# A change to a kernel

A Trainium2 kernel in raw Bass. Each change is traced through the code before it is run; then its result is given, and at the end why.

## The inputs

From the reference program:

~~~python
kernel_name = 'mk_recurrent_d1_jaxref_r8_101bc4'
_drawn_inputs = setup_inputs
def setup_inputs(seed: int=0):
    np.random.seed(seed)
    _w = jnp.asarray
    def _L0_attn_setup():
        import math
        import jax, jax.numpy as jnp
        import numpy as np
        B, N, D, H = (8, 128, 256, 16)
        d = D // H
        key = jax.random.key(seed)
        ks = jax.random.split(key, 4)
        scale = 1.0 / math.sqrt(D)
        x = jax.random.normal(ks[0], (B, N, D), dtype=jnp.float32)
        Wq = jax.random.normal(ks[1], (D, D), dtype=jnp.float32) * scale
        Wk = jax.random.normal(ks[2], (D, D), dtype=jnp.float32) * scale
        Wv = jax.random.normal(ks[3], (D, D), dtype=jnp.float32) * scale
        bq = jnp.zeros((D,), dtype=jnp.float32)
        bk = jnp.zeros((D,), dtype=jnp.float32)
        bv = jnp.zeros((D,), dtype=jnp.float32)
        return {'x': x, 'Wq': Wq, 'bq': bq, 'Wk': Wk, 'bk': bk, 'Wv': Wv, 'bv': bv}
    _L0_attn_in = _L0_attn_setup()
    def _L0_ffn_setup():
        import jax, jax.numpy as jnp
        import numpy as np
        E, H, I = (8, 256, 512)
        TOP_K = 1
        B, S = (1, 256)
        key = jax.random.key(seed)
        ks = jax.random.split(key, 7)
        std = 0.02
        return {'hidden_states': jax.random.normal(ks[0], (B, S, H), dtype=jnp.float32), 'router_w': jax.random.normal(ks[1], (E, H), dtype=jnp.float32) * std, 'gate_up_proj': jax.random.normal(ks[2], (E, H, 2 * I), dtype=jnp.float32) * std, 'down_proj': jax.random.normal(ks[3], (E, I, H), dtype=jnp.float32) * std, 'shared_gate_w': jax.random.normal(ks[4], (H, I), dtype=jnp.float32) * std, 'shared_up_w': jax.random.normal(ks[5], (H, I), dtype=jnp.float32) * std, 'shared_down_w': jax.random.normal(ks[6], (I, H), dtype=jnp.float32) * std}
    _L0_ffn_in = _L0_ffn_setup()
    _d = {'L0_attn_x': _L0_attn_in['x'], 'L0_attn_Wq': _L0_attn_in['Wq'], 'L0_attn_bq': _L0_attn_in['bq'], 'L0_attn_Wk': _L0_attn_in['Wk'], 'L0_attn_bk': _L0_attn_in['bk'], 'L0_attn_Wv': _L0_attn_in['Wv'], 'L0_attn_bv': _L0_attn_in['bv'], 'L0_ffn_router_w': _L0_ffn_in['router_w'], 'L0_ffn_gate_up_proj': _L0_ffn_in['gate_up_proj'], 'L0_ffn_down_proj': _L0_ffn_in['down_proj'], 'L0_ffn_shared_gate_w': _L0_ffn_in['shared_gate_w'], 'L0_ffn_shared_up_w': _L0_ffn_in['shared_up_w'], 'L0_ffn_shared_down_w': _L0_ffn_in['shared_down_w']}
    _x0 = _d['L0_attn_x']
    _d['L0_attn_x'] = jax.random.normal(jax.random.fold_in(jax.random.key(seed), 1), (16, 256, 256), dtype=_x0.dtype)
    del _x0
    return _d
def setup_inputs(seed=0):
    import zlib
    import numpy as np
    out = dict(_drawn_inputs(seed))
    spreads = {'L0_attn_bq': (0.0, 0.8), 'L0_attn_bk': (0.0, 0.8), 'L0_attn_bv': (0.0, 0.8)}
    factors = {'L0_attn_Wq': 8.0,
     'L0_attn_Wk': 8.0,
     'L0_attn_Wv': 8.0,
     'L0_ffn_router_w': 8.0,
     'L0_ffn_gate_up_proj': 8.0,
     'L0_ffn_down_proj': 8.0,
     'L0_ffn_shared_gate_w': 4.722,
     'L0_ffn_shared_up_w': 4.683,
     'L0_ffn_shared_down_w': 4.657}
    for name, (base, spread) in spreads.items():
        noise = np.random.default_rng([zlib.crc32(name.encode()), seed]).standard_normal(out[name].shape)
        drawn = base * np.exp(spread * noise) if base else spread * noise
        out[name] = jnp.asarray(drawn.astype(out[name].dtype))
    for name, factor in factors.items():
        out[name] = (out[name] * factor).astype(out[name].dtype)
    return out
~~~

## The kernel

This version passes the check below. Parts that the changes do not touch are left out, as marked.

~~~python
from contextlib import ExitStack
import concourse.bass as bass
from concourse import mybir
F32, F32R, I32 = mybir.dt.float32, mybir.dt.float32r, mybir.dt.int32
ACT = mybir.ActivationFunctionType
ALU = mybir.AluOpType
AX = mybir.AxisListType
P = 128
B, N, D, H = 16, 256, 256, 16
DH = D // H
T = B * N
TT = T // P
KD = D // P
E, F = 8, 512
KF = F // P
SLOTS = TT + E - 1
UH = 8
UNITS = B * H // UH
UW = UH * N
RING = 4
EPS = 1e-5
SPLIT_ROWS = 3 * DH
MROW = 64
PAIRS = B // 2
ZT = 3
AHEAD = 5
GT = 8
SBUF_END = 229344
def wait(eng, sem, value):
    if not isinstance(value, int) or value > 0:
        eng.wait_ge(sem, value)
def build(nc, x, wq, wk, wv, bq, bk, bv, rw, wgu, wdn, wsg, wsu, wsd, out):
    ctx = ExitStack()
    with ctx:
        at = [16512]
        def sb(name, shape, dt=F32):
            n = 4
            for k in shape[1:]:
                n *= k
            t = nc.alloc_sbuf_tensor_at(name, shape, dt, offset=at[0])
            at[0] += (n + 31) // 32 * 32
            assert at[0] <= SBUF_END, (name, at[0])
            return t
        def sem(name):
            return ctx.enter_context(nc.semaphore(name))
        xn_d = nc.dram_tensor("xn_d", [T, D], F32, kind="Internal").ap()
        xs_d = nc.dram_tensor("xs_d", [SLOTS * P, D], F32, kind="Internal").ap()
        ys_d = nc.dram_tensor("ys_d", [SLOTS * P, D], F32, kind="Internal").ap()
        s_d = nc.dram_tensor("s_d", [T, D], F32, kind="Internal").ap()
        qk_d = nc.dram_tensor("qk_d", [UNITS, 2, 2, P, N], F32, kind="Internal").ap()
# ... lines 51 to 56 left out
        SG = late[:, 0:KD * 2 * F].rearrange("p (k f) -> p k f", k=KD)
        SD = late[:, KD * 2 * F:].rearrange("p (k f) -> p k f", k=KF)
        PT = late[:, 0:2048].rearrange("p (k c) -> p k c", k=2)
        xst = late[:, 2048:3072].rearrange("p (s j c) -> p s j c", s=2, j=2)
        wg_at = at[0]
        WG = sb("WG", [P, E, KD, 2 * F])
        WD = sb("WD", [P, E, KF, D])
# ... lines 64 to 66 left out
        xnr = sb("xnr", [P, GT, D])
        xT0 = sb("xT0", [P, 4, KD, P])
        zero = sb("zero", [P, ZT, D])
        stats = sb("stats", [P, TT, 6])
# ... lines 71 to 86 left out
        before = sb("before", [P, P])
# ... lines 88 to 95 left out
        QP = [sb(f"QP{w}", [P, UW], F32R) for w in range(RING)]
        KP = [sb(f"KP{w}", [P, UW], F32R) for w in range(RING)]
        stag = sb("stag", [P, 2, 2, N], F32R)
        xa = sb("xa", [P, 2, 2, D])
        xT = sb("xT", [P, 2, KD, N])
        V = sb("V", [P, 2, 2, H, 2 * DH])
        WQKV = sb("WQKV", [P, 3, KD, D])
        RW = sb("RW", [P, KD, E])
        bqk = sb("bqk", [P, 2, 2])
        bvb = sb("bvb", [P, D])
        OTs = sb("OTs", [P, 2, N])
# ... lines 107 to 113 left out
        xin = sb("xin", [P, 2, D])
        xTf = sb("xTf", [P, 2, KD, P])
        sgb = sb("sgb", [P, 2, F])
        hb = sb("hb", [P, 2, F])
# ... lines 118 to 126 left out
        ps = ctx.enter_context(nc.psum_tensor("ps", [P, 8, 512], F32))
        SA = [ps[:, a, :].rearrange("p (h k) -> p h k", k=N) for a in range(3)]
        PROJ, ST, PV, TRN = 3, 4, 6, 7
        SC = 8
# ... lines 131 to 140 left out
        xt_ready, xt_copied = sem("xt_ready"), sem("xt_copied")
        qk_ready, qk_hi, qk_lo = sem("qk_ready"), sem("qk_hi"), sem("qk_lo")
        qk_out = [sem(f"qk_out{w}") for w in range(RING)]
        packed = [sem(f"packed{w}") for w in range(RING)]
# ... lines 145 to 164 left out
        def groups(eng, body):
            body(0)
            with eng.Fori(1, TT // GT) as i:
                body(i)
        def pairs(eng, body):
            body(0)
            with eng.Fori(1, PAIRS - 2) as i:
                body(i)
            body(PAIRS - 2)
            body(PAIRS - 1)
        def count(i, w, per=1, extra=0):
            return i * (RING * per) + (w * per + extra)
        def exists(i, w, ahead):
            return not isinstance(i, int) or RING * i + w + ahead < UNITS
        def slot_use(i, w):
            return w % RING, i + (w // RING + 1)
        FIRST_SHARED, TURNS = SLOTS, SLOTS + TT
        def turns(body):
            def kind(q):
                return "routed" if 0 <= q < FIRST_SHARED else "shared" if FIRST_SHARED <= q < TURNS else None
            def flat(q0, q1):
                for q in range(q0, q1):
                    body(q // 2, q % 2, kind(q), kind(q - 1), kind(q + 1), kind(q + 2))
            def loop(q0, q1):
                assert (q1 - q0) % 2 == 0
                same = (kind(q0),) * 4
                with body.engine.Fori(q0 // 2, q0 // 2 + (q1 - q0) // 2) as i:
                    body(i, q0 % 2, *same)
                    body(i + q0 % 2, 1 - q0 % 2, *same)
# ... lines 194 to 198 left out
        def q_of(h, p):
            return h * 2 + p
        def before_turn(h, p):
            return (h, 0) if p else (h - 1, 1)
        def shared_use(h, p):
            return h - ((SLOTS + 1 - p) // 2 - 1)
        @block.sync
        def _(sp):
# ... lines 207 to 209 left out
            for a, w in enumerate((wq, wk, wv)):
                sp.dma_start(WQKV[:, a, :, :], w.rearrange("(k p) c -> p k c", p=P)).then_inc(const_in, 16)
            sp.dma_start(RW[:, :, :], rw.rearrange("(k p) e -> p k e", p=P)).then_inc(const_in, 16)
            for a, w in enumerate((bq, bk)):
                sp.dma_start(bqk[:, a, :], w).then_inc(const_in, 16)
            sp.dma_start(bvb[:, :], bv.broadcast_to([P, D])).then_inc(const_in, 16)
            def store_xn(i):
                for hf in range(2):
                    sp.wait_ge(xn_ready, i * GT + (hf + 1) * GT // 2)
                    sp.dma_start(xn_d[bass.ds(i * (GT * P) + hf * P * GT // 2, P * GT // 2), :]
                                 .rearrange("(t p) c -> p t c", p=P),
                                 xnr[:, hf * GT // 2:(hf + 1) * GT // 2, :]).then_inc(xn_out[hf], 16)
            groups(sp, store_xn)
            for hf in range(2):
                sp.wait_ge(xn_out[hf], 16 * (TT // GT))
            def rows(b, parity, dst, done):
                sp.dma_start(dst[:, parity, :, :], xn_d[bass.ds(b * N, N), :].rearrange("(j p) c -> p j c", p=P))\
                  .then_inc(done[parity], 16)
            def store_qk(i, w):
                s, _ = slot_use(i, w)
                sp.wait_ge(qk_hi, count(i, w, 1, 1))
                sp.wait_ge(qk_lo, count(i, w, 1, 1))
                sp.dma_start(qk_d[bass.ds(count(i, w), 1), :, :, :, :].rearrange("u a l p t -> p (u a l) t"),
                             stag[:, :, :, :].rearrange("p a l t -> p (a l) t").bitcast(F32)).then_inc(qk_out[s], 16)
            def pack(i, w):
                s, use = slot_use(i, w)
                u, stored, used = count(i, w), use * 16, count(i, w, 4, -4 * (RING - 1))
                if not isinstance(i, int):
                    used, stored = sp.to_reg(used), sp.to_reg(stored)
                wait(sp, pv_done, used)
                sp.wait_ge(qk_out[s], stored)
                def part(a, l0, l1):
                    return qk_d[bass.ds(u, 1), a, l0:l1, :, :].rearrange("u l (d h) t -> (u l d) (h t)", h=UH)
                sp.dma_start(QP[s][0:2 * DH, :].bitcast(F32), part(0, 0, 2)).then_inc(packed[s], 16)
                sp.dma_start(QP[s][2 * DH:3 * DH, :].bitcast(F32), part(0, 0, 1)).then_inc(packed[s], 16)
                sp.dma_start(KP[s][0:DH, :].bitcast(F32), part(1, 0, 1)).then_inc(packed[s], 16)
                sp.dma_start(KP[s][DH:3 * DH, :].bitcast(F32), part(1, 0, 2)).then_inc(packed[s], 16)
            def max_rows(i, w):
                s, _ = slot_use(i, w)
                sp.wait_ge(m_hi, count(i, w, 1, 1))
                sp.wait_ge(m_lo, count(i, w, 1, 1))
                for l in range(2):
                    sp.dma_start(QP[s][MROW + l:MROW + l + 1, :].bitcast(F32).rearrange("o (r q) -> o r q", q=P),
                                 mm[:, l, :].bitcast(F32)).then_inc(m_in[s], 16)
# ... lines 254 to 258 left out
            rows(2, 0, xst, xst_in)
            for w in range(AHEAD):
                store_qk(0, w)
                if w < 3:
                    pack(0, w)
                if w == 2:
                    for s in range(SLOTS // ZT):
                        sp.dma_start(xs_d[s * ZT * P:(s + 1) * ZT * P, :].rearrange("(t p) c -> p t c", p=P),
                                     zero[:, :, :]).then_inc(zero_out, 16)
            max_rows(0, 0)
            def step(i, w):
                m, b = w % 2, i * 2 + w // 2
                if exists(i, w, 3):
                    pack(i, w + 3)
                if m == 0 and exists(i, w, 6):
                    sp.wait_ge(xt_ready, b + 2)
                    rows(b + 3, (w // 2 + 1) % 2, xst, xst_in)
                if exists(i, w, 4) and not (isinstance(i, int) and RING * i + w == 0):
                    store_qk(i, w + 4)
                if exists(i, w, 1):
                    max_rows(i, w + 1)
                if m == 0:
                    wait(sp, s_added, count(i, w, 1, 0))
                    if not (isinstance(i, int) and RING * i + w == 0):
                        store_s(b - 1)
                    if exists(i, w, 2):
                        rows(b + 1, (w // 2 + 1) % 2, xa, xa_in)
            def store_s(b):
                sp.dma_start(s_d[bass.ds(b * N, N), :].rearrange("(j p) c -> p j c", p=P), sst[:, :, :])\
                  .then_inc(s_out, 16)
            def body(i):
                for w in range(RING):
                    step(i, w)
            pairs(sp, body)
            for j in range(2):
                sp.wait_ge(scattered[j], 16 * B)
            def load_in(h, p, kind):
                row = q_of(h, p) * P if kind == "routed" else q_of(h, p) * P - FIRST_SHARED * P
                src = xs_d if kind == "routed" else xn_d
                sp.dma_start(xin[:, p, :], src[bass.ds(row, P), :]).then_inc(xin_in[p], 16)
            sp.wait_ge(s_reduced, SC * UNITS)
            sp.wait_ge(pv_done, 4 * UNITS)
            load_in(0, 0, "routed")
            load_in(0, 1, "routed")
            sp.wait_ge(s_added, UNITS)
# ... lines 304 to 330 left out
        def _(pool):
# ... lines 332 to 359 left out
            def load_expert(e):
                pool.dma_start(WG[:, bass.ds(e, 1), :, :], wgu[bass.ds(e, 1)].rearrange("o (k p) f -> p (o k) f", p=P))\
                    .then_inc(wg_in, 16)
                pool.dma_start(WD[:, bass.ds(e, 1), :, :], wdn[bass.ds(e, 1)].rearrange("o (k p) c -> p (o k) c", p=P))\
                    .then_inc(wg_in, 16)
            def scatter(i, w):
                b, par = i * 2 + w // 2, (w // 2) % 2
                pool.wait_ge(xa_in[par], i * 16 + 16)
                for j in range(2):
                    wait(pool, scattered[j], b * 16)
                    g.tensor_copy(idx2[:, j:j + 1], dest[:, bass.ds(b * 2 + j, 1)]).then_inc(xr_ready, 1)
                    g.tensor_tensor(xr[:, j, :], xa[:, par, j, :],
                                    score[:, bass.ds(b * 2 + j, 1)].to_broadcast([P, D]), ALU.mult).then_inc(xr_ready, 1)
                pool.wait_ge(xr_ready, b * 4 + 4)
# ... lines 374 to 377 left out
            def add_xn(i, w):
                m, par = w % 2, (w // 2) % 2
                pool.wait_ge(normed, count(i, w, 1, 1))
                cols = slice(P * m, P * m + P)
                g.tensor_tensor(sst[:, :, cols], sst[:, :, cols], xa[:, par, :, cols], ALU.add).then_inc(s_added, 1)
            def body(i):
                for w in range(RING):
                    if w % 2 == 0:
                        scatter(i, w)
                    if not (isinstance(i, int) and i == 0 and w == 0):
                        add_xn(i, w - 1)
                    if w == 1:
                        load_expert(i)
            pairs(pool, body)
            add_xn(PAIRS, -1)
            def turn(h, p, kind, last, nxt, after):
                q, (h1, p1) = q_of(h, p), before_turn(h, p)
                if kind == "shared":
                    if isinstance(q, int) and q == FIRST_SHARED:
                        for k in range(2):
                            pool.wait_ge(y_out[k], 16 * ((SLOTS + 1 - k) // 2))
# ... lines 399 to 405 left out
                if last == "shared":
# ... lines 407 to 411 left out
                    wait(pool, o_out[p1], use * 16 - 16)
                    g.tensor_tensor(ob[:, p1, :], o1[:, p1, :], xl[:, p1, :], ALU.add).then_inc(o_done, 1)
            turn.engine = pool
            turns(turn)
        @block.scalar
        def _(act):
            a_ = nc.scalar
            act.wait_ge(var_done, 1)
            a_.activation(root[:, :], var[:, :], ACT.Sqrt).then_inc(root_done, 1)
            def copy_t(i):
                for j in range(GT):
                    act.wait_ge(tr_ready, i * GT + j + 1)
                    wait(act, lg_ready, i * GT + j - 3)
                    a_.activation(xT0[:, j % 4, :, :].rearrange("p k c -> p (k c)"), ps[:, j % 4, 0:N], ACT.Copy)\
                      .then_inc(tr_copied, 1)
            groups(act, copy_t)
            act.wait_ge(neg_max, 1)
            a_.activation(score[:, :], tmp[:, :], ACT.Exp, scale=-1.0).then_inc(exp_max, 1)
            def xt_copy(b, par):
                act.wait_ge(xt_ready, b + 1)
                a_.activation(xT[:, par, :, :].rearrange("p k c -> p (k c)"), ps[:, TRN, :], ACT.Copy)\
                  .then_inc(xt_copied, 1)
            def hi_parts(i, w):
                act.wait_ge(qk_ready, count(i, w, 1, 1))
                if not (isinstance(i, int) and RING * i + w == 0):
                    s, use = slot_use(i, w - 1) if w % RING else (RING - 1, i + w // RING)
                    act.wait_ge(qk_out[s], use * 16)
                for a in range(2):
                    ins = a_.activation(stag[:, a, 0, :], ps[:, PROJ, a * N:(a + 1) * N], ACT.Identity,
                                        bias=bqk[:, a, w % 2:w % 2 + 1])
                ins.then_inc(qk_hi, 1)
            def max_hi(i, w):
                act.wait_ge(mt_ready, count(i, w, 1, 1))
                if not (isinstance(i, int) and RING * i + w == 0):
                    s, use = slot_use(i, w - 1) if w % RING else (RING - 1, i + w // RING)
                    act.wait_ge(m_in[s], use * 32)
                a_.mul(mm[:, 0, :], ps[0:16, TRN, 0:P], -1.0).then_inc(m_hi, 1)
            act.wait_ge(const_in, 16 * 7)
            xt_copy(0, 0)
            hi_parts(0, 0)
            xt_copy(1, 1)
            hi_parts(0, 1)
            hi_parts(0, 2)
            hi_parts(0, 3)
            xt_copy(2, 0)
            hi_parts(0, 4)
            max_hi(0, 0)
            def exps(i, w, c):
                gr, kt, hp = c // 4, c // 2 % 2, c % 2
                act.wait_ge(st_ready, count(i, w, 8, c + 1))
                if hp == 0:
                    wait(act, pv_done, count(i, w, 4, 2 * gr + kt - 1))
                a_.activation(PT[:, kt, hp * 512:hp * 512 + 512], ps[:, ST + c % 2, :], ACT.Exp,
                              scale=DH ** -0.5).then_inc(exp_done, 1)
            def o_copy(i, w, gr):
                act.wait_ge(pv_done, count(i, w, 4, 2 * gr + 2))
                wait(act, ot_ready, count(i, w, 1, 0))
                a_.activation(OTs[:, gr, :], ps[:, PV, 0:N], ACT.Copy).then_inc(o_copied, 1)
            def step(i, w):
                exps(i, w, 0)
                if exists(i, w, 4) and not (isinstance(i, int) and RING * i + w == 0):
                    hi_parts(i, w + 4)
                for c in range(1, 5):
                    exps(i, w, c)
                if exists(i, w, 1):
                    max_hi(i, w + 1)
                exps(i, w, 5)
                o_copy(i, w, 0)
                exps(i, w, 6)
                exps(i, w, 7)
                if w % 2 == 1 and exists(i, w, 5):
                    xt_copy(i * 2 + (w // 2 + 3), (w // 2 + 1) % 2)
                o_copy(i, w, 1)
            def body(i):
                for w in range(RING):
                    step(i, w)
            pairs(act, body)
            def xf_copy(h, p):
                q = q_of(h, p)
                act.wait_ge(xf_ready, q + 1)
                wait(act, up_ready, q - 1)
                a_.activation(xTf[:, p, :, :].rearrange("p k c -> p (k c)"), ps[:, 5, 0:D], ACT.Copy)\
                  .then_inc(xf_copied, 1)
            xf_copy(0, 0)
            def turn(h, p, kind, last, nxt, after):
                q, (h1, p1) = q_of(h, p), before_turn(h, p)
                if kind:
                    act.wait_ge(gate_ready, q + 1)
                    wait(act, h_done, q - 1)
                    a_.activation(sgb[:, p, :], ps[:, 2 * p, :], ACT.Silu).then_inc(silu_done, 1)
                if nxt:
                    xf_copy(*((h, 1) if p == 0 else (h + 1, 0)))
                if last == "shared":
                    act.wait_ge(y_copied, q)
                    a_.activation(gz[:, p1, :], yb[:, p1, :], ACT.Silu).then_inc(z_silu, 1)
            turn.engine = act
            turns(turn)
        @block.vector
        def _(dve):
            v = nc.vector
            done = [0]
            def chain(ins):
                done[0] += 1
                ins.then_inc(link, 1)
                dve.wait_ge(link, done[0])
# ... lines 517 to 524 left out
            v.tensor_copy(mean[:, :], mv[:, :, 0])
            v.tensor_scalar(var[:, :], mv[:, :, 1], EPS, None, ALU.add).then_inc(var_done, 1)
            dve.wait_ge(root_done, 1)
            chain(v.reciprocal(rstd[:, :], root[:, :]))
            chain(v.tensor_tensor(tmp[:, :], rstd[:, :], rstd[:, :], ALU.mult))
            chain(v.tensor_tensor(tmp[:, :], tmp[:, :], var[:, :], ALU.mult))
            chain(v.tensor_scalar(tmp[:, :], tmp[:, :], -0.5, 1.5, ALU.mult, ALU.add))
            chain(v.tensor_tensor(rstd[:, :], rstd[:, :], tmp[:, :], ALU.mult))
            def normalise(i):
                for j in range(GT):
                    t = i * GT + j
                    wait(dve, tr_ready, t - (GT - 1))
                    if j % (GT // 2) == 0:
                        wait(dve, xn_out[2 * j // GT], i * 16)
                    v.tensor_scalar(xnr[:, j, :], x_all[:, bass.ds(t, 1), :], mean[:, bass.ds(t, 1)],
                                    rstd[:, bass.ds(t, 1)], ALU.subtract, ALU.mult).then_inc(xn_ready, 1)
            groups(dve, normalise)
            dve.wait_ge(pool_const, 8)
# ... lines 543 to 555 left out
            dve.wait_ge(exp_max, 1)
            chain(v.tensor_scalar(score[:, :], score[:, :], 1.0, None, ALU.add))
            chain(v.reciprocal(score[:, :], score[:, :]))
            dve.wait_ge(rank_ready, 1)
            chain(v.tensor_copy(cand[:, :, :].rearrange("p t e -> p (t e)"), ps[:, ST + 1, 0:TT * E]))
            chain(v.memset(lg[:, :, 0], 1.0))
            for e in range(E):
                ins = v.tensor_tensor_scan(incl[:, :, e], lg[:, :, 0], cand[:, :, e], 0.0, ALU.mult, ALU.add)
            chain(ins)
            chain(v.tensor_tensor(steps[:, :, :], incl[:, TT - 1, :].rearrange("p (e o) -> p e o", o=1)
                                  .to_broadcast([P, E, TT]), steps[:, :, :], ALU.is_gt))
            chain(v.reduce_sum(nt[:, :], steps[:, :, :], AX.X))
            chain(v.tensor_tensor_scan(tend[:, :], lg[:, 0:E, 0], nt[:, :], 0.0, ALU.mult, ALU.add))
            chain(v.tensor_tensor(base[:, :], tend[:, :], nt[:, :], ALU.subtract))
            chain(v.tensor_scalar(base[:, :], base[:, :], float(P), None, ALU.mult))
            chain(v.tensor_tensor(incl[:, :, :], incl[:, :, :], cand[:, :, :], ALU.subtract))
            chain(v.tensor_tensor(incl[:, :, :], incl[:, :, :], base[:, :].rearrange("p (o e) -> p o e", o=1)
                                  .to_broadcast([P, TT, E]), ALU.add))
            chain(v.tensor_tensor(incl[:, :, :].rearrange("p t e -> p (t e)"),
                                  incl[:, :, :].rearrange("p t e -> p (t e)"), ps[:, ST, 0:TT * E], ALU.add))
            chain(v.tensor_tensor(incl[:, :, :], incl[:, :, :], oh[:, :, :], ALU.mult))
            chain(v.reduce_sum(destf[:, :], incl[:, :, :], AX.X))
            chain(v.tensor_copy(dest[:, :], destf[:, :]))
            chain(v.tensor_tensor(slot_f[:, :, :], slot_f[:, :, :], tend[:, :].rearrange("p (o e) -> p o e", o=1)
                                  .to_broadcast([P, SLOTS + 1, E]), ALU.is_ge))
            chain(v.reduce_sum(eidf[:, :], slot_f[:, :, :], AX.X))
            chain(v.tensor_scalar(eidf[:, :], eidf[:, :], float(E - 1), None, ALU.min))
            v.tensor_copy(eid[0:1, :], eidf[0:1, :]).then_inc(routed, 1)
            def lo_parts(i, w):
                dve.wait_ge(qk_hi, count(i, w, 1, 1))
                for a in range(2):
                    ins = v.scalar_tensor_tensor(stag[:, a, 1, :], ps[:, PROJ, a * N:(a + 1) * N],
                                                 bqk[:, a, w % 2:w % 2 + 1], stag[:, a, 0, :].bitcast(F32),
                                                 ALU.add, ALU.subtract)
                ins.then_inc(qk_lo, 1)
            def v_copy(n_done, par, j):
                dve.wait_ge(v_ready, n_done)
                v.tensor_tensor(V[:, par, j, :, 0:DH], ps[:, PROJ, 0:D].rearrange("p (h d) -> p h d", d=DH),
                                bvb[:, :].rearrange("p (h d) -> p h d", d=DH), ALU.add).then_inc(v_copied, 1)
            def reduce_chunk(i, w, c):
                j, hp = c // 4, c % 4
                dve.wait_ge(s_ready, count(i, w, SC, c + 1))
                v.reduce_max(mx[:, w % 2, 2 * hp:2 * hp + 2, j], SA[c % 3], AX.X).then_inc(s_reduced, 1)
            def max_lo(i, w):
                dve.wait_ge(m_hi, count(i, w, 1, 1))
                v.scalar_tensor_tensor(mm[:, 1, :], ps[0:16, TRN, 0:P], -1.0, mm[:, 0, :].bitcast(F32),
                                       ALU.mult, ALU.subtract).then_inc(m_lo, 1)
            def norm(i, w):
                dve.wait_ge(ot_ready, count(i, w, 1, 1))
                o = ps[:, TRN, :].rearrange("p (g j h c) -> p g j h c", g=2, j=2, h=4)
                v.reciprocal(rden[:, :], ps[:, TRN, :].rearrange("p (r c) -> p r c", c=2 * DH)[:, :, DH])\
                 .then_inc(inv_done, 1)
                dve.wait_ge(inv_done, count(i, w, 1, 1))
                if w % 2 == 0:
                    wait(dve, s_out, (i * 2 + w // 2) * 16)
                inv = rden[:, :].rearrange("p (g j h o) -> p g j h o", g=2, j=2, h=4)
                for gr in range(2):
                    col = P * (w % 2) + 4 * DH * gr
                    ins = v.tensor_tensor(sst[:, :, col:col + 4 * DH].rearrange("p j (h d) -> p j h d", d=DH),
                                          o[:, gr, :, :, 0:DH], inv[:, gr, :, :, :].to_broadcast([P, 2, 4, DH]), ALU.mult)
                ins.then_inc(normed, 1)
            for w in range(4):
                lo_parts(0, w)
            dve.wait_ge(pads_set, 3 * RING + 1)
            v_copy(1, 0, 0)
            v_copy(2, 0, 1)
            lo_parts(0, 4)
            for c in range(SC):
                reduce_chunk(0, 0, c)
            max_lo(0, 0)
            for c in range(SC):
                reduce_chunk(0, 1, c)
            def step(i, w):
                first = isinstance(i, int) and RING * i + w == 0
                def ahead(c):
                    if exists(i, w, 2):
                        reduce_chunk(i, w + 2, c)
                ahead(0)
                if exists(i, w, 4) and not first:
                    lo_parts(i, w + 4)
                ahead(1)
                if not first:
                    norm(i, w - 1)
                ahead(2)
                ahead(3)
                if exists(i, w, 1):
                    max_lo(i, w + 1)
                ahead(4)
                ahead(5)
                if exists(i, w, 2):
                    v_copy(count(i, w, 1, 3), (w // 2 + 1) % 2, w % 2)
                ahead(6)
                ahead(7)
            def body(i):
                for w in range(RING):
                    step(i, w)
            pairs(dve, body)
            norm(PAIRS, -1)
            def turn(h, p, kind, last, nxt, after):
                q, (h1, p1) = q_of(h, p), before_turn(h, p)
                if last:
                    dve.wait_ge(ht_ready, q)
                    wait(dve, y_ready, q - 2)
                    v.tensor_copy(hTs[:, p1, :, :].rearrange("p k c -> p (k c)"), ps[:, 4, :]).then_inc(ht_copied, 1)
                if kind:
                    dve.wait_ge(silu_done, q + 1)
                    dve.wait_ge(up_ready, q + 1)
                    wait(dve, ht_ready, q - 1)
                    v.tensor_tensor(hb[:, p, :], sgb[:, p, :], ps[:, 2 * p + 1, :], ALU.mult).then_inc(h_done, 1)
                if last:
                    dve.wait_ge(y_ready, q)
                    y = ps[:, 6 + p1, 0:D]
                    if last == "routed":
                        wait(dve, y_out[p1], h1 * 16)
                        v.tensor_copy(yb[:, p1, :], y).then_inc(y_copied, 1)
                    else:
                        if isinstance(q, int) and q <= FIRST_SHARED + 2:
                            for k in range(2):
                                dve.wait_ge(y_out[k], 16 * ((SLOTS + 1 - k) // 2))
                        wait(dve, z_silu, q - (FIRST_SHARED + 2))
                        dve.wait_ge(r_in[p1], shared_use(h1, p1) * 16)
                        v.tensor_tensor(yb[:, p1, :], y, rb[:, p1, :], ALU.add).then_inc(y_copied, 1)
            turn.engine = dve
            turns(turn)
        @block.tensor
        def _(pe):
            mmul = nc.tensor.matmul
            pe.wait_ge(pool_const, 8)
            pe.wait_ge(const_in, 16 * 7)
            def transpose(dst, src):
                return nc.tensor.transpose(dst, src, ident[:, :])
            def logits(i):
                def tr(j):
                    pe.wait_ge(xn_ready, i * GT + j + 1)
                    wait(pe, tr_copied, i * GT + j - 3)
                    for k in range(KD):
                        ins = transpose(ps[:, j % 4, k * P:(k + 1) * P], xnr[:, j, k * P:(k + 1) * P])
                    ins.then_inc(tr_ready, 1)
                def lo(j):
                    pe.wait_ge(tr_copied, i * GT + j + 1)
                    for k in range(KD):
                        ins = mmul(ps[:, TRN, bass.ds((i * GT + j) * E, E)], xT0[:, j % 4, k, :], RW[:, k, :],
                                   start=(k == 0), stop=(k == KD - 1))
                    ins.then_inc(lg_ready, 1)
                tr(0)
                tr(1)
                for j in range(2, GT):
                    tr(j)
                    lo(j - 2)
                lo(GT - 2)
                lo(GT - 1)
            groups(pe, logits)
            pe.wait_ge(oh_ready, 1)
            hot = oh[:, :, :].rearrange("p t e -> p (t e)")
            mmul(ps[:, ST, 0:TT * E], before[:, :], hot, start=True, stop=True)
            mmul(ps[:, ST + 1, 0:TT * E], ones[:, :], hot, start=True, stop=True).then_inc(rank_ready, 1)
            pe.wait_ge(routed, 1)
            def xt(b, par, nth):
                pe.wait_ge(xst_in[par], nth * 16)
                for j in range(2):
                    for k in range(KD):
                        ins = transpose(ps[:, TRN, k * N + j * P:k * N + (j + 1) * P],
                                        xst[:, par, j, k * P:(k + 1) * P])
                ins.then_inc(xt_ready, 1)
            def qk_part(w, par, a):
                for k in range(KD):
                    ins = mmul(ps[:, PROJ, a * N:(a + 1) * N], WQKV[:, a, k, w % 2 * P:(w % 2 + 1) * P],
                               xT[:, par, k, :], start=(k == 0), stop=(k == KD - 1))
                return ins
            def qk(w, par):
                qk_part(w, par, 0)
                qk_part(w, par, 1).then_inc(qk_ready, 1)
            def v_tile(par, j):
                for k in range(KD):
                    ins = mmul(ps[:, PROJ, 0:D], xT[:, par, k, j * P:(j + 1) * P], WQKV[:, 2, k, :],
                               start=(k == 0), stop=(k == KD - 1))
                ins.then_inc(v_ready, 1)
            def scores(i, w, c):
                s, use = slot_use(i, w)
                j, hp = c // 4, c % 4
                if c == 0:
                    pe.wait_ge(packed[s], use * 64)
                wait(pe, s_reduced, count(i, w, SC, (-1, 0, -2)[c] if c < 3 else c - 2))
                for h in range(2):
                    col = (2 * hp + h) * N
                    ins = mmul(SA[c % 3][:, h, :], QP[s][0:SPLIT_ROWS, col + j * P:col + (j + 1) * P],
                               KP[s][0:SPLIT_ROWS, col:col + N], start=True, stop=True)
                ins.then_inc(s_ready, 1)
            def max_t(i, w):
                pe.wait_ge(s_reduced, count(i, w, SC, SC))
                transpose(ps[0:16, TRN, 0:P], mx[:, w % 2, :, :].rearrange("p h j -> p (h j)")).then_inc(mt_ready, 1)
            def scores_t(i, w, c):
                s, use = slot_use(i, w)
                gr, kt, hp = c // 4, c // 2 % 2, c % 2
                if c == 0:
                    pe.wait_ge(m_in[s], use * 32)
                wait(pe, exp_done, count(i, w, 8, c - 1))
                for h in range(2):
                    col = (4 * gr + 2 * hp + h) * N
                    ins = mmul(ps[:, ST + c % 2, h * N:(h + 1) * N], KP[s][:, col + kt * P:col + (kt + 1) * P],
                               QP[s][:, col:col + N], start=True, stop=True)
                ins.then_inc(st_ready, 1)
            def weighted(i, w, gr, kt):
                pe.wait_ge(exp_done, count(i, w, 8, 4 * gr + 2 * kt + 2))
                if kt == 0:
                    wait(pe, o_copied, count(i, w, 2, gr))
                for h in range(4):
                    head = UH * (w % 2) + 4 * gr + h
                    ins = mmul(ps[32 * h:32 * h + 32, PV, 0:N], V[:, (w // 2) % 2, kt, head, :],
                               PT[:, kt, h * N:(h + 1) * N], start=(kt == 0), stop=(kt == 1),
                               tile_position=(0, 32 * h))
                ins.then_inc(pv_done, 1)
            def out_t(i, w):
                pe.wait_ge(o_copied, count(i, w, 2, 2))
                for gr in range(2):
                    for j in range(2):
                        c = (2 * gr + j) * P
                        ins = transpose(ps[:, TRN, c:c + P], OTs[:, gr, j * P:(j + 1) * P])
                ins.then_inc(ot_ready, 1)
            xt(0, 0, 1)
            pe.wait_ge(xt_copied, 1)
            qk(0, 0)
            xt(1, 1, 1)
            pe.wait_ge(qk_lo, 1)
            qk(1, 0)
            pe.wait_ge(xt_copied, 2)
            pe.wait_ge(qk_lo, 2)
            qk(2, 1)
            pe.wait_ge(qk_lo, 3)
            qk(3, 1)
            pe.wait_ge(qk_lo, 4)
            v_tile(0, 0)
            pe.wait_ge(v_copied, 1)
            v_tile(0, 1)
            xt(2, 0, 2)
            pe.wait_ge(v_copied, 2)
            pe.wait_ge(xt_copied, 3)
            qk(4, 0)
            for c in range(SC):
                scores(0, 0, c)
            max_t(0, 0)
            for c in range(SC):
                scores(0, 1, c)
            def step(i, w):
                m, par = w % 2, w // 2
                first = isinstance(i, int) and RING * i + w == 0
                def ahead(c):
                    if exists(i, w, 2):
                        scores(i, w + 2, c)
                scores_t(i, w, 0)
                ahead(0)
                scores_t(i, w, 1)
                ahead(1)
                if not first:
                    pe.wait_ge(m_lo, count(i, w, 1, 1))
                    out_t(i, w - 1)
                scores_t(i, w, 2)
                ahead(2)
                scores_t(i, w, 3)
                weighted(i, w, 0, 0)
                ahead(3)
                scores_t(i, w, 4)
                if exists(i, w, 1):
                    if first:
                        pe.wait_ge(m_lo, 1)
                    else:
                        pe.wait_ge(normed, count(i, w, 1, 0))
                    max_t(i, w + 1)
                ahead(4)
                scores_t(i, w, 5)
                weighted(i, w, 0, 1)
                ahead(5)
                if exists(i, w, 2):
                    if exists(i, w, 4):
                        pe.wait_ge(qk_lo, count(i, w, 1, 5))
                    else:
                        pe.wait_ge(v_copied, count(i, w, 1, 2))
                    v_tile(1 - par, m)
                scores_t(i, w, 6)
                ahead(6)
                scores_t(i, w, 7)
                weighted(i, w, 1, 0)
                if m == 1 and exists(i, w, 5):
                    pe.wait_ge(m_lo, count(i, w, 1, 2))
                    xt(None, 1 - par, i + 2 + par)
                ahead(7)
                if exists(i, w, 5):
                    pe.wait_ge(v_copied, count(i, w, 1, 3))
                    if m == 1:
                        pe.wait_ge(xt_copied, i * 2 + (par + 4))
                    of = par if m == 0 else 1 - par
                    qk_part(w + 5, of, 0)
                weighted(i, w, 1, 1)
                if exists(i, w, 5):
                    qk_part(w + 5, of, 1).then_inc(qk_ready, 1)
            def body(i):
                for w in range(RING):
                    step(i, w)
            pairs(pe, body)
            pe.wait_ge(normed, UNITS - 1)
            out_t(PAIRS, -1)
            def xf(h, p):
                q = q_of(h, p)
                pe.wait_ge(xin_in[p], h * 16 + 16)
                wait(pe, xf_copied, q)
                for k in range(KD):
                    ins = transpose(ps[:, 5, k * P:(k + 1) * P], xin[:, p, k * P:(k + 1) * P])
                ins.then_inc(xf_ready, 1)
            pe.wait_ge(exp_done, 8 * UNITS)
            xf(0, 0)
            pe.wait_ge(wg_in, 2 * 16 * E)
            pe.wait_ge(s_reduced, SC * UNITS)
            pe.wait_ge(normed, UNITS)
            def turn(h, p, kind, last, nxt, after):
                q, (h1, p1) = q_of(h, p), before_turn(h, p)
                def gate_up(half, done):
                    for k in range(KD):
                        ws = SG[:, k, half * F:(half + 1) * F] if kind == "shared" else \
                            WG[:, bass.ds(e_now, 1), k, half * F:(half + 1) * F]
                        ins = mmul(ps[:, 2 * p + half, :], xTf[:, p, k, :], ws, start=(k == 0), stop=(k == KD - 1))
                    ins.then_inc(done, 1)
                if kind == "shared" and isinstance(q, int) and q == FIRST_SHARED:
                    pe.wait_ge(sh_in, 3 * 16)
                if kind:
# ... lines 880 to 893 left out
                if nxt:
                    xf(*((h, 1) if p == 0 else (h + 1, 0)))
                if last:
                    if last == "routed":
# ... lines 898 to 900 left out
                    for k in range(KF):
                        ws = SD[:, k, :] if last == "shared" else WD[:, bass.ds(e_last, 1), k, :]
                        ins = mmul(ps[:, 6 + p1, 0:D], hTs[:, p1, k, :], ws, start=(k == 0), stop=(k == KF - 1))
                    ins.then_inc(y_ready, 1)
            turn.engine = pe
            turns(turn)
def kernel(**inputs):
# ... lines 908 to 911 left out
    def by_dim(w):
        return np.ascontiguousarray(w.reshape(w.shape[:-1] + (2, UH, DH)).swapaxes(-1, -2).reshape(w.shape))
    arrays = {
        "x": a["attn_x"].reshape(T, D),
# ... lines 916 to 923 left out
    for name, v in arrays.items():
        v = np.ascontiguousarray(v)
        maps["in_" + name] = v
        args.append(nc.dram_tensor("in_" + name, v.shape, F32, kind="ExternalInput").ap())
    args.append(nc.dram_tensor("out", (T, D), F32, kind="ExternalOutput").ap())
    build(nc, *args)
    r = run_bass_kernel_spmd(nc, [maps], core_ids=[0])
    return r.results[0]["out"].reshape(B, N, D)
~~~

## The check

Each version is built for the chip and then run in the instruction-level simulator with its race detector on. The run must end, and the outputs must be finite and agree with the reference within bounds. A version can fail by a data race, a semaphore race, a deadlock, NaN or inf, wrong values, a read of memory that it has not written, or a refusal by the build. The simulator fills memory that was never written with NaN and refuses most reads of bytes that still belong to an earlier tile.

## Change 1, to the kernel above

~~~diff
--- before.py
+++ after.py
@@ -227,8 +227,8 @@
                   .then_inc(done[parity], 16)
             def store_qk(i, w):
                 s, _ = slot_use(i, w)
-                sp.wait_ge(qk_hi, count(i, w, 1, 1))
-                sp.wait_ge(qk_lo, count(i, w, 1, 1))
+                sp.wait_ge(qk_hi, count(i, w, 2, 2))
+                sp.wait_ge(qk_lo, count(i, w, 2, 2))
                 sp.dma_start(qk_d[bass.ds(count(i, w), 1), :, :, :, :].rearrange("u a l p t -> p (u a l) t"),
                              stag[:, :, :, :].rearrange("p a l t -> p (a l) t").bitcast(F32)).then_inc(qk_out[s], 16)
             def pack(i, w):
@@ -273,8 +273,6 @@
                 if m == 0 and exists(i, w, 6):
                     sp.wait_ge(xt_ready, b + 2)
                     rows(b + 3, (w // 2 + 1) % 2, xst, xst_in)
-                if exists(i, w, 4) and not (isinstance(i, int) and RING * i + w == 0):
-                    store_qk(i, w + 4)
                 if exists(i, w, 1):
                     max_rows(i, w + 1)
                 if m == 0:
@@ -283,6 +281,8 @@
                         store_s(b - 1)
                     if exists(i, w, 2):
                         rows(b + 1, (w // 2 + 1) % 2, xa, xa_in)
+                if exists(i, w, 5):
+                    store_qk(i, w + 5)
             def store_s(b):
                 sp.dma_start(s_d[bass.ds(b * N, N), :].rearrange("(j p) c -> p j c", p=P), sst[:, :, :])\
                   .then_inc(s_out, 16)
@@ -431,15 +431,16 @@
                 act.wait_ge(xt_ready, b + 1)
                 a_.activation(xT[:, par, :, :].rearrange("p k c -> p (k c)"), ps[:, TRN, :], ACT.Copy)\
                   .then_inc(xt_copied, 1)
-            def hi_parts(i, w):
-                act.wait_ge(qk_ready, count(i, w, 1, 1))
-                if not (isinstance(i, int) and RING * i + w == 0):
+            def hi_part(i, w, a):
+                act.wait_ge(qk_ready, count(i, w, 2, a + 1))
+                if a == 0 and not (isinstance(i, int) and RING * i + w == 0):
                     s, use = slot_use(i, w - 1) if w % RING else (RING - 1, i + w // RING)
                     act.wait_ge(qk_out[s], use * 16)
-                for a in range(2):
-                    ins = a_.activation(stag[:, a, 0, :], ps[:, PROJ, a * N:(a + 1) * N], ACT.Identity,
-                                        bias=bqk[:, a, w % 2:w % 2 + 1])
-                ins.then_inc(qk_hi, 1)
+                a_.activation(stag[:, a, 0, :], ps[:, PROJ, a * N:(a + 1) * N], ACT.Identity,
+                              bias=bqk[:, a, w % 2:w % 2 + 1]).then_inc(qk_hi, 1)
+            def hi_parts(i, w):
+                hi_part(i, w, 0)
+                hi_part(i, w, 1)
             def max_hi(i, w):
                 act.wait_ge(mt_ready, count(i, w, 1, 1))
                 if not (isinstance(i, int) and RING * i + w == 0):
@@ -468,10 +469,7 @@
                 wait(act, ot_ready, count(i, w, 1, 0))
                 a_.activation(OTs[:, gr, :], ps[:, PV, 0:N], ACT.Copy).then_inc(o_copied, 1)
             def step(i, w):
-                exps(i, w, 0)
-                if exists(i, w, 4) and not (isinstance(i, int) and RING * i + w == 0):
-                    hi_parts(i, w + 4)
-                for c in range(1, 5):
+                for c in range(5):
                     exps(i, w, c)
                 if exists(i, w, 1):
                     max_hi(i, w + 1)
@@ -481,7 +479,11 @@
                 exps(i, w, 7)
                 if w % 2 == 1 and exists(i, w, 5):
                     xt_copy(i * 2 + (w // 2 + 3), (w // 2 + 1) % 2)
+                if exists(i, w, 5):
+                    hi_part(i, w + 5, 0)
                 o_copy(i, w, 1)
+                if exists(i, w, 5):
+                    hi_part(i, w + 5, 1)
             def body(i):
                 for w in range(RING):
                     step(i, w)
@@ -582,12 +584,11 @@
             chain(v.tensor_scalar(eidf[:, :], eidf[:, :], float(E - 1), None, ALU.min))
             v.tensor_copy(eid[0:1, :], eidf[0:1, :]).then_inc(routed, 1)
             def lo_parts(i, w):
-                dve.wait_ge(qk_hi, count(i, w, 1, 1))
                 for a in range(2):
-                    ins = v.scalar_tensor_tensor(stag[:, a, 1, :], ps[:, PROJ, a * N:(a + 1) * N],
-                                                 bqk[:, a, w % 2:w % 2 + 1], stag[:, a, 0, :].bitcast(F32),
-                                                 ALU.add, ALU.subtract)
-                ins.then_inc(qk_lo, 1)
+                    dve.wait_ge(qk_hi, count(i, w, 2, a + 1))
+                    v.scalar_tensor_tensor(stag[:, a, 1, :], ps[:, PROJ, a * N:(a + 1) * N],
+                                           bqk[:, a, w % 2:w % 2 + 1], stag[:, a, 0, :].bitcast(F32),
+                                           ALU.add, ALU.subtract).then_inc(qk_lo, 1)
             def v_copy(n_done, par, j):
                 dve.wait_ge(v_ready, n_done)
                 v.tensor_tensor(V[:, par, j, :, 0:DH], ps[:, PROJ, 0:D].rearrange("p (h d) -> p h d", d=DH),
@@ -631,8 +632,6 @@
                     if exists(i, w, 2):
                         reduce_chunk(i, w + 2, c)
                 ahead(0)
-                if exists(i, w, 4) and not first:
-                    lo_parts(i, w + 4)
                 ahead(1)
                 if not first:
                     norm(i, w - 1)
@@ -646,6 +645,8 @@
                     v_copy(count(i, w, 1, 3), (w // 2 + 1) % 2, w % 2)
                 ahead(6)
                 ahead(7)
+                if exists(i, w, 5):
+                    lo_parts(i, w + 5)
             def body(i):
                 for w in range(RING):
                     step(i, w)
@@ -721,10 +722,10 @@
                 for k in range(KD):
                     ins = mmul(ps[:, PROJ, a * N:(a + 1) * N], WQKV[:, a, k, w % 2 * P:(w % 2 + 1) * P],
                                xT[:, par, k, :], start=(k == 0), stop=(k == KD - 1))
-                return ins
+                ins.then_inc(qk_ready, 1)
             def qk(w, par):
                 qk_part(w, par, 0)
-                qk_part(w, par, 1).then_inc(qk_ready, 1)
+                qk_part(w, par, 1)
             def v_tile(par, j):
                 for k in range(KD):
                     ins = mmul(ps[:, PROJ, 0:D], xT[:, par, k, j * P:(j + 1) * P], WQKV[:, 2, k, :],
@@ -776,14 +777,14 @@
             pe.wait_ge(xt_copied, 1)
             qk(0, 0)
             xt(1, 1, 1)
-            pe.wait_ge(qk_lo, 1)
+            pe.wait_ge(qk_lo, 2)
             qk(1, 0)
             pe.wait_ge(xt_copied, 2)
             pe.wait_ge(qk_lo, 2)
             qk(2, 1)
-            pe.wait_ge(qk_lo, 3)
+            pe.wait_ge(qk_lo, 6)
             qk(3, 1)
-            pe.wait_ge(qk_lo, 4)
+            pe.wait_ge(qk_lo, 8)
             v_tile(0, 0)
             pe.wait_ge(v_copied, 1)
             v_tile(0, 1)
@@ -827,7 +828,7 @@
                 ahead(5)
                 if exists(i, w, 2):
                     if exists(i, w, 4):
-                        pe.wait_ge(qk_lo, count(i, w, 1, 5))
+                        pe.wait_ge(qk_lo, count(i, w, 2, 10))
                     else:
                         pe.wait_ge(v_copied, count(i, w, 1, 2))
                     v_tile(1 - par, m)
@@ -847,7 +848,7 @@
                     qk_part(w + 5, of, 0)
                 weighted(i, w, 1, 1)
                 if exists(i, w, 5):
-                    qk_part(w + 5, of, 1).then_inc(qk_ready, 1)
+                    qk_part(w + 5, of, 1)
             def body(i):
                 for w in range(RING):
                     step(i, w)
~~~

### Trace

1. The hunks, in order.
 - `store_qk`: waits on `qk_hi`, `qk_lo` go from `count(i, w, 1, 1)` to `count(i, w, 2, 2)`.
 - SP `step`: `store_qk(i, w + 4)` is removed; `store_qk(i, w + 5)` is added at the end.
 - ACT: `hi_parts` becomes two `hi_part` calls, each incrementing `qk_hi`, each waiting on `qk_ready`; reads PROJ (bank 3), writes `stag`.
 - ACT `step`: `hi_parts(i, w + 4)` leaves the front; `hi_part(i, w + 5, 0)` and `(…, 1)` go around `o_copy(i, w, 1)`.
 - DVE `lo_parts`: one `qk_hi` wait and one `qk_lo` increment per part.
 - DVE `step`: `lo_parts(i, w + 4)` is replaced by `lo_parts(i, w + 5)` at the end.
 - PE `qk_part`/`qk`: `qk_ready` is incremented per part.
 - PE prologue: `qk_lo` waits 1, 3, 4 become 2, 6, 8; the unchanged line between them reads `pe.wait_ge(qk_lo, 2)`.
 - PE `step`: the wait before `v_tile` becomes `count(i, w, 2, 10)`; the last `qk_part` loses its own increment.

2. Counts of the new semaphores. UNITS = 16·16/8 = 32. Each unit u now gives two increments of `qk_ready`, `qk_hi` and `qk_lo`, so unit u is finished at 2u+2. `store_qk` asks 2u+2: unit 0 asks 2, unit 17 asks 36, unit 31 asks 64, the final total. `hi_part` asks 2u+1 and 2u+2 of `qk_ready`, and `lo_parts` the same of `qk_hi`. These agree.

3. Does the move to w+5 cover every unit once? The prologue handles units 0 to 4 on SP, ACT and DVE. Step 0 now handles 5, a middle step 13 handles 18, and step 26 handles 31; `exists(i, w, 5)` is false from step 27. PE computes the same set in `qk_part(w + 5, of, …)`. No unit is missing or doubled.

4. Can the moved blocks wait in a circle? In step w, ACT's `hi_part(i, w + 5, 0)` waits for the store of unit w+4, which SP issues at the end of step w-1. That store needs `qk_lo` of unit w+4, made at the end of DVE step w-1. SP step w-1 needs at most `s_added` of w-1, hence norm of unit w-2, which DVE does in step w-1. `hi_part` for a=0 needs PE's first part, issued ahead of `weighted(i, w, 1, 1)`; that first part asks `v_copied` w+3 and, for odd w, `xt_copied`, both produced earlier on their queues. `pack(i, w + 3)` needs the store of w+3 from step w-2. Nothing points backwards, so the circle does not form.

5. Is `stag` safe? `hi_part` for a=0 waits for `qk_out` of the previous unit, a=1 follows it on the same strict FIFO engine, and DVE follows `qk_hi`. The store reads after both full counts. The previous unit's store has then finished reading before either part is rewritten, which settles `stag`. No operand changes form.

6. The removed waits on PROJ. `ps[:, PROJ, …]` is 512 fp32 per partition, exactly one 2 KiB bank, bank 3; part a=0 takes columns 0:256 and a=1 takes 256:512. In the steady step, `pe.wait_ge(qk_lo, count(i, w, 2, 10))` asks, for step 0, 10 = units 0 to 4; for step 13, 36 = units 0 to 17. That protects `v_tile` from readers of the former unit. At step 27 it asks 64, the total. Good.

7. The prologue, by hand. PE runs `qk(0, 0)`, then `xt(1, 1, 1)`, then waits `qk_lo` 2, which is all of unit 0, and runs `qk(1, 0)`. Before `qk(2, 1)` it waits `xt_copied` 2 and `qk_lo` 2. The old counting put both units at 2; under the new counting 2 means only unit 0, and unit 1 ends at 4. Does anything else hold `qk(2, 1)` back until unit 1 is read? ACT's order is `xt_copy(1, 1)` and then `hi_parts(0, 1)`, so `xt_copied` 2 fires before unit 1's reads. PE's own matmuls wait for nothing more. Meanwhile `hi_part(0, 1, 0)` also has to wait for `qk_out[0]` 16, the DMA of unit 0, at about 2 µs by the Trainium skill's DMA page. So `qk(2, 1)` rewrites bank 3 columns 0:512 while ACT and DVE still owe their reads of unit 1. Nothing orders write against reads; in time the write very likely comes first and unit 1 is lost. This is a genuine race.

8. A second place: is a half of bank 3 read while the other is written? In `qk`, part 0 increments `qk_ready` to 1 and part 1 starts with no wait. `hi_part(0, 0, 0)` needs only `qk_ready` 1 (plus `xt_copy(0, 0)`, already done), so ACT reads columns 0:256 while PE writes 256:512, on all four quadrants. The Trainium skill's PSUM page says that a TensorE write and a ScalarE read of one bank and quadrant collide even at disjoint columns, and must be guarded by bank. The old code incremented only after the second part. DVE's a=0 read can meet the same write.

9. The same in a step: ACT's `hi_part(i, w + 5, 0)` waits on part 0 only, while PE passes `weighted(i, w, 1, 1)` after `exp_done` 8 and writes part 1. No `qk_hi` wait stands between, so the overlap recurs in every step that has a unit w+5.

10. Next prologue waits: 6 before `qk(3, 1)` is units 0 to 2, and 8 before `v_tile(0, 0)` is units 0 to 3. These are right, and come after the damage. The omitted parts of `scatter`, `turn` and `turns` do not bear on PROJ in the prologue.

11. Weighing: the unordered accesses to bank 3 in the prologue are met first, from unit 0's bank sharing and certainly from unit 2's early overwrite. Wrong values would follow from the overwritten unit 1, yet the race detector should report the missing order beforehand. No hang is expected. The forecast is a data race on the PROJ bank.

Verdict before the run: it fails with a data race (chance of passing: 3 in 100).

### Result

The version failed with a data race.

~~~text
PsumBankConflict: PSUM bank conflict (core 0): Activation READ(ps) and the earlier PE WRITE(ps) both use PSUM bank 3, partitions 0-31, and nothing orders them: the earlier instruction is PE instruction #138 and engine Activation is only synchronized with PE instructions through #136.
Prior Instruction I-3483 :  PE Matmult out=[dt.float32@ps_set+1792:[[4096, 128], [1, 256]]] in=[dt.float32@xT_94_set+256:[[1024, 128], [1, 256]], dt.float32@WQKV_96_set+768:[[1536, 128], [1, 128]]] start_tensor_calc=False stop_tensor_calc=True tile_size=(128, 128) tile_position=(0, 0)  update:S[qk_ready]++1
Current Instruction I-1301 : ACT Activation wait:S[qk_ready]>=1 out=[dt.float32r@stag_92_set:[[1024, 128], [1, 256]]] in=[dt.float32@ps_set+1536:[[4096, 128], [1, 256]], dt.float32@bqk_98_set:[[4, 128], [1, 1]], 1, 0] func=ActivationFunctionType.Identity  update:S[qk_hi]++1
~~~

## Trying a fix

Step 8 found this: Activation's `ps_set+1536` read, released by `qk_ready` >= 1, meets PE's `ps_set+1792` write, #138, ordered only through #136. PE must await each first half's `qk_lo` before its second, also in step 9's place; step 7's `qk(2, 1)` needs 4.

~~~diff
--- before.py
+++ after.py
@@ -726,4 +726,5 @@
             def qk(w, par):
                 qk_part(w, par, 0)
+                pe.wait_ge(qk_lo, 2 * w + 1)
                 qk_part(w, par, 1)
             def v_tile(par, j):
@@ -781,5 +782,5 @@
             qk(1, 0)
             pe.wait_ge(xt_copied, 2)
-            pe.wait_ge(qk_lo, 2)
+            pe.wait_ge(qk_lo, 4)
             qk(2, 1)
             pe.wait_ge(qk_lo, 6)
@@ -849,4 +850,5 @@
                 weighted(i, w, 1, 1)
                 if exists(i, w, 5):
+                    pe.wait_ge(qk_lo, count(i, w, 2, 11))
                     qk_part(w + 5, of, 1)
             def body(i):
~~~

`qk_lo` 2u+1 follows both reads of unit u's first half, so PE, ACT and DVE take bank 3 in turn, and `lo_parts` no longer meets the second `hi_part`. The risk is a circle: DVE reaches `lo_parts(i, w + 5)` after `ahead(7)`, whose scores PE has issued, and ACT's store of w+4 belongs to SP step w-1. `weighted(i, w, 1, 1)` stays ahead of the wait. A hidden fault in left-out lines remains possible, but a pass is likely. Chance of passing: 88 in 100.

The patched version passed the check.

The run confirms that bank 3 is now handed over in order and that the added waits form no circle. It was not run on a chip. The patch cures the fault and keeps the split halves and the move to `w + 5`. It gives up issuing a second half while ACT or DVE still owes a read of the first. No run tested the `qk(2, 1)` hunk or the one in `step` alone.

## Why change 1 failed

The deciding rule is the Trainium skill's PSUM page: two different engines among TensorE, ScalarE and VectorE may not be in one bank and quadrant at once, whatever the columns. Before the change, `qk_part(w + 5, of, 1).then_inc(qk_ready, 1)` and its twin in `qk` held every reader back until both halves were written. On a chip the page measured this pairing as `PSUM_COLLISION`, with colliding reads returning wrong data. Whether the two overlap in time here was not run.

The trace in hindsight. The forecast was right, and step 8 decided it. Step 4's "at most `s_added`" is too narrow: in SP step w-1, `max_rows` also waits for `m_lo` of unit w, which DVE makes later in its own step w-1.

Step 7's second fault is real by the count, but the failing run stopped before it could show. Step 9's recurrence inside `step` did not show either; the patched version has a wait for each.

Step 8 missed one more meeting in bank 3. In the failing version `qk_hi` rises after ACT's first read of a unit, so DVE's first read in `lo_parts` can meet ACT's second read, and nothing orders the two. The patch orders them, because PE writes the second half only after DVE's first read and ACT's second `hi_part` waits for that write.

Step 4's conclusion that no circle forms is borne out. The patched version keeps the order of the queues, only adds waits and raises one, and still ends, so the failing version's fewer waits form no circle either.

To carry over. When a completion increment is split so that readers start on half of a PSUM bank, check whether any other engine, TensorE writing or ScalarE or VectorE reading or writing, can still be in that bank and quadrant, whichever half it uses, and recount every wait on the semaphore, including those the diff leaves unchanged.
